# A change to a kernel

A Trainium2 kernel in raw Bass. Each change is traced through the code before it is run; then its result is given, and at the end why.

## The inputs

From the reference program:

~~~python
kernel_name = 'mk_adaln_ffn_d1_seqx_r2_61f93a'
_drawn_inputs = setup_inputs
def setup_inputs(seed: int=0):
    np.random.seed(seed)
    _w = jnp.asarray
    def _rec_inputs():
        import jax
        import jax.numpy as jnp
        _rk = jax.random.key(seed)
        x = -7.109e-05 + 0.9999 * jax.random.normal(jax.random.fold_in(_rk, 1), (8, 512, 2048), jnp.float32)
        _lenS = 512 - jax.random.randint(jax.random.fold_in(_rk, 7), (8,), 0, max(1, 512 // 4) + 1, jnp.int32)
        _lenS2 = 512 - jax.random.randint(jax.random.fold_in(_rk, 8), (8,), 0, max(1, 512 // 4) + 1, jnp.int32)
        itok_B_4_50 = jax.random.randint(jax.random.fold_in(_rk, 11), (8,), 4, 51, jnp.int32)
        return (x, itok_B_4_50)
    x, itok_B_4_50 = _rec_inputs()
    def _L0_cond_setup():
        import jax, jax.numpy as jnp
        import numpy as np
        RANK = 16
        ALPHA = 16.0
        SCALING = ALPHA / RANK
        key = jax.random.key(seed)
        k1, k2, k3, k4 = jax.random.split(key, 4)
        batch, n_tok, d_in, d_out, n_adapters, rank = (8, 1024, 2048, 2048, 64, RANK)
        x = jax.random.normal(k1, (batch, n_tok, d_in), dtype=jnp.float32)
        A = jax.random.normal(k2, (n_adapters, d_out, rank), dtype=jnp.float32) * 0.02
        B = jax.random.normal(k3, (n_adapters, rank, d_in), dtype=jnp.float32)
        adapter_ids = jax.random.randint(k4, (batch,), 0, n_adapters, dtype=jnp.int32)
        return {'x': x, 'A': A, 'B': B, 'adapter_ids': adapter_ids}
    _L0_cond_all = _L0_cond_setup()
    _L0_cond_in = {k: v for k, v in _L0_cond_all.items() if k in ('A', 'B')}
    del _L0_cond_all
    def _L0_ffn_setup():
        import jax, jax.numpy as jnp
        import numpy as np
        BATCH, TOK, DIM, OUT = (4, 1024, 2048, 2048)
        E, R, TOP_K = (8, 16, 2)
        SCALING = 16.0 / R
        key = jax.random.key(seed)
        ks = jax.random.split(key, 6)
        return {'x': jax.random.normal(ks[0], (BATCH, TOK, DIM), dtype=jnp.float32), 'W_base': jax.random.normal(ks[1], (OUT, DIM), dtype=jnp.float32) / np.sqrt(DIM), 'b_base': jax.random.normal(ks[2], (OUT,), dtype=jnp.float32) * 0.01, 'W_gate': jax.random.normal(ks[3], (E, DIM), dtype=jnp.float32) * 0.01, 'A': jax.random.normal(ks[4], (E, R, DIM), dtype=jnp.float32) / np.sqrt(DIM), 'B': jax.random.normal(ks[5], (OUT, OUT // OUT * R * 0 + R), dtype=jnp.float32)[None].repeat(E, 0) * 0.0 + jax.random.normal(ks[5], (E, OUT, R), dtype=jnp.float32) * 0.02}
    _L0_ffn_all = _L0_ffn_setup()
    _L0_ffn_in = {k: v for k, v in _L0_ffn_all.items() if k in ('W_base', 'b_base', 'W_gate', 'A', 'B')}
    del _L0_ffn_all
    return {'x': x, 'itok_B_4_50': itok_B_4_50, 'L0_cond_A': _L0_cond_in['A'], 'L0_cond_B': _L0_cond_in['B'], 'L0_ffn_W_base': _L0_ffn_in['W_base'], 'L0_ffn_b_base': _L0_ffn_in['b_base'], 'L0_ffn_W_gate': _L0_ffn_in['W_gate'], 'L0_ffn_A': _L0_ffn_in['A'], 'L0_ffn_B': _L0_ffn_in['B']}
def setup_inputs(seed=0):
    import zlib
    import numpy as np
    out = dict(_drawn_inputs(seed))
    spreads = {}
    factors = {'L0_ffn_b_base': 8.0}
    for name, (base, spread) in spreads.items():
        noise = np.random.default_rng([zlib.crc32(name.encode()), seed]).standard_normal(out[name].shape)
        drawn = base * np.exp(spread * noise) if base else spread * noise
        out[name] = jnp.asarray(drawn.astype(out[name].dtype))
    for name, factor in factors.items():
        out[name] = (out[name] * factor).astype(out[name].dtype)
    return out
~~~

## The kernel

This version passes the check below.

~~~python
from contextlib import ExitStack
import concourse.bass as bass
from concourse import mybir
F32 = mybir.dt.float32
BF16 = mybir.dt.bfloat16
I32 = mybir.dt.int32
ALU = mybir.AluOpType
ACT = mybir.ActivationFunctionType
AX_X = mybir.AxisListType.X
P = 128
BATCH, TOK, DIM = 8, 512, 2048
RANK = 16
EXPERTS = 8
CH = DIM // P
QUARTERS = 4
QW = DIM // QUARTERS
QC = CH // QUARTERS
STRIPS = 4
SUB = TOK // P
PARTS = 3
HOLD = RANK + EXPERTS
TOP_K = 2
TIE = 2.0 ** -120
EG = EXPERTS * RANK + EXPERTS
QUAD = P // 4
PAIR = 2 * RANK
ROUNDS = BATCH // STRIPS
X_SLOTS = 12
B_SLOTS = 2
Z_SLOTS = 3
WARM_UP = 6
SP_GATHERS, ACT_GATHERS, POOL_GATHERS = (0, 1, 2), (3, 4, 5), (6, 7)
def place(b):
    return 2 * (b % STRIPS) + b // STRIPS
def quarters(b, *which):
    return [(b, q) for q in which]
def chunks(b, first, end):
    return [(b, c) for c in range(first, end)]
STORE_ORDER = (quarters(0, 0, 1, 2) + quarters(1, 0, 1, 2) + quarters(2, 0, 1) + quarters(0, 3) + quarters(1, 3)
               + quarters(2, 2, 3) + [(b, q) for b in range(3, BATCH) for q in range(QUARTERS)])
X_SLOT = {}
X_TURN = {}
for k in range(BATCH * QUARTERS):
    at = divmod(k, QUARTERS)
    X_SLOT[at] = k if k < X_SLOTS else X_SLOT[STORE_ORDER[k - X_SLOTS]]
    X_TURN[at] = 1 if k < X_SLOTS else X_TURN[STORE_ORDER[k - X_SLOTS]] + 1
OUT_ORDER = (chunks(0, 0, 12) + chunks(1, 0, 12) + chunks(2, 0, 8) + chunks(0, 12, 16) + chunks(1, 12, 16)
             + chunks(2, 8, 16) + [(b, c) for b in range(3, BATCH) for c in range(CH)])
OUT_BANK = ([0, 1, 2, 3, 4, 0, 1, 2, 4, 0, 1, 2]
            + [3, 0, 1, 2, 4, 0, 1, 2, 3, 4, 0, 1]
            + [2, 3, 0, 1, 2, 3, 0, 1] + [4, 5, 2, 3] + [0, 1, 4, 5]
            + [4, 5, 0, 1, 2, 3, 4, 5]
            + [0, 1, 2, 3, 4, 5, 0, 1, 2, 3, 4, 5, 0, 1, 2, 3]
            + [4, 5, 0, 1, 4, 5, 0, 1, 2, 3, 4, 5, 0, 1, 2, 3]
            + [(4 + n) % 6 for n in range((BATCH - 5) * CH)])
OUT_NUMBER = {at: n for n, at in enumerate(OUT_ORDER)}
OUT_BEFORE = [max([m for m in range(n) if OUT_BANK[m] == OUT_BANK[n]], default=None) for n in range(BATCH * CH)]
SETS = [(0, 0), (1, 0), (2, 0), (0, 1), (3, 0), (1, 1), (2, 1), (3, 1)]
def adaln_ffn_kernel(nc, xT, ids, A, B, WT, bias, EgT, BeT, fold, spread, block8, rank_desc, ident, out):
    with ExitStack() as ctx:
        def sb(name, shape, dt=F32):
            return ctx.enter_context(nc.sbuf_tensor(name, shape, dt))
        def ps(name):
            return ctx.enter_context(nc.psum_tensor(name, [P, TOK], F32))
        def sem(name):
            return ctx.enter_context(nc.semaphore(name))
        x_sb = sb("x_sb", [P, X_SLOTS, QC, TOK])
        m_sb = sb("m_sb", [P, ROUNDS, QUARTERS, STRIPS, QW])
        w_ring = m_sb[:, 1, :, :, :]
        early = m_sb[:, 0, 2:4, :, :].rearrange("p q s n -> p (q s n)")
        eg_sb = early[:, 0:CH * EG].rearrange("p (c n) -> p c n", c=CH)
        own_at = CH * EG
        own_sb = early[:, own_at:own_at + BATCH * P].rearrange("p (b k r) -> p b k r", b=BATCH, r=RANK)
        ht_at = own_at + BATCH * P
        ht_sb = early[:, ht_at:ht_at + P]
        block8_sb = early[:, ht_at + P:ht_at + 2 * P].rearrange("p (i r) -> p i r", r=RANK)
        desc_at = ht_at + 2 * P
        desc_raw = early[:, desc_at:desc_at + SUB * EXPERTS].rearrange("p (s e) -> p s e", s=SUB)
        lg_at = desc_at + (SUB + 2) * EXPERTS
        lg_sb = early[:, lg_at:lg_at + RANK + 2 * EXPERTS]
        desc2 = early[:, desc_at + SUB * EXPERTS:desc_at + (SUB + 2) * EXPERTS].rearrange("p (k e) -> p k e", k=2)
        a_raw = m_sb[:, 0, 1, :, :].rearrange("p s n -> p (s n)").rearrange("p (b c r) -> p b c r", b=BATCH, c=CH)
        a_sb = sb("a_sb", [P, CH, BATCH, RANK])
        b_raw = sb("b_raw", [P, B_SLOTS, CH, RANK])
        b_sb = sb("b_sb", [P, B_SLOTS, CH, 2, RANK])
        be_sb = sb("be_sb", [P, DIM])
        g_sb = sb("g_sb", [P, QUARTERS, QW])
        bias_sb = sb("bias_sb", [P, CH])
        ids_sb = sb("ids_sb", [1, BATCH], I32)
        fold_raw = sb("fold_raw", [P, ROUNDS, P], BF16)
        fold_sb = sb("fold_sb", [P, ROUNDS, P])
        mask_sb = sb("mask_sb", [P, 2, RANK])
        hd_sb = sb("hd_sb", [P, BATCH, 2, RANK])
        head_sb = sb("head_sb", [P, BATCH, HOLD])
        desc_sb = sb("desc_sb", [P, STRIPS, EXPERTS])
        ident_sb = sb("ident_sb", [P, P])
        bx_sb = sb("bx_sb", [P, TOK])
        z_sb = sb("z_sb", [P, SUB, EXPERTS, RANK])
        zt_sb = sb("zt_sb", [P, Z_SLOTS, TOK])
        ties = sb("ties", [P, STRIPS, EXPERTS, EXPERTS])
        shift_sb = sb("shift_sb", [P, SUB, EXPERTS])
        exp_sb = sb("exp_sb", [P, SUB, EXPERTS])
        apart = sb("apart", [P, SUB, EXPERTS, EXPERTS])
        goes_first = apart
        ahead = sb("ahead", [P, SUB, EXPERTS, EXPERTS])
        rank_sb = sb("rank_sb", [P, SUB, EXPERTS])
        kept = sb("kept", [P, SUB, EXPERTS])
        route = sb("route", [P, SUB, EXPERTS])
        top = sb("top", [P, SUB])
        total = sb("total", [P, SUB])
        share = sb("share", [P, SUB])
        out_ps = [ps(f"out_ps{i}") for i in range(4)]
        g_ps = [ps(f"g_ps{i}") for i in range(2)]
        bx_ps = ps("bx_ps")
        tok_ps = ps("tok_ps")
        out_bank = out_ps + g_ps
        m_bank = [out_ps] * 4 + [g_ps + [tok_ps, bx_ps]] + [out_ps] * 3
        hl_ps = tok_ps[:, 0:EG]
        h_ps = bx_ps[:, 0:P]
        head_ps = tok_ps[:, 0:BATCH * (RANK + 2 * EXPERTS)].rearrange("p (b h) -> p b h", b=BATCH)
        hold_ps = tok_ps[:, 0:SUB * HOLD].rearrange("p (s h) -> p s h", s=SUB)
        ids_loaded = sem("ids_loaded")
        a_loaded = sem("a_loaded")
        a_pooled = sem("a_pooled")
        be_loaded = sem("be_loaded")
        eg_loaded = sem("eg_loaded")
        consts_loaded = sem("consts_loaded")
        ident_loaded = sem("ident_loaded")
        b_loaded = [sem(f"b_loaded{i}") for i in range(B_SLOTS)]
        b_ready = sem("b_ready")
        a_dve = sem("a_dve")
        a_act = sem("a_act")
        w_loaded = [sem(f"w_loaded{i}") for i in range(QUARTERS)]
        x_loaded = [sem(f"x_loaded{i}") for i in range(X_SLOTS)]
        x_stored = [sem(f"x_stored{i}") for i in range(X_SLOTS)]
        w_used = sem("w_used")
        warm_ready = sem("warm_ready")
        desc_step = sem("desc_step")
        tables_ready = sem("tables_ready")
        own_ready = sem("own_ready")
        hl_done = sem("hl_done")
        ht_ready = sem("ht_ready")
        lg_ready = sem("lg_ready")
        h_done = sem("h_done")
        hd_ready = sem("hd_ready")
        head_done = sem("head_done")
        head_ready = sem("head_ready")
        g_ready = sem("g_ready")
        m_done = sem("m_done")
        m_ready = sem("m_ready")
        bx_done = sem("bx_done")
        bx_ready = sem("bx_ready")
        hold_done = sem("hold_done")
        step = sem("step")
        shifted = sem("shifted")
        exp_ready = sem("exp_ready")
        z_ready = sem("z_ready")
        zt_done = sem("zt_done")
        zt_ready = sem("zt_ready")
        out_done = sem("out_done")
        out_ready = sem("out_ready")
        N_CONSTS = 6
        block = ctx.enter_context(nc.Block())
        def gather_a(eng, b, loaded):
            index = eng.value_load(ids_sb[0:1, b:b + 1], min_val=0, max_val=A.shape[0] - 1)
            p = place(b)
            eng.dma_start(a_raw[:, p:p + 1, :, :], A[bass.ds(index, 1)].rearrange("a p c r -> p a c r")).then_inc(loaded, 16)
        def pack_a(s, copy):
            part = slice(s * QC, (s + 1) * QC)
            return copy(a_sb[:, part, :, :], a_raw[:, :, part, :].rearrange("p b c r -> p c b r"))
        def x_chunk(b, c):
            return x_sb[:, X_SLOT[b, c // QC], c % QC, :]
        @block.sync
        def _(sp):
            sp.dma_start(ids_sb[:, :], ids).then_inc(ids_loaded, 16)
            def load_w(q, s):
                if q > 0:
                    sp.wait_ge(w_used, (q - 1) * QUARTERS + s + 1)
                sp.dma_start(w_ring[:, s, :, :], WT[q, s]).then_inc(w_loaded[s], 16)
            load_w(0, 0)
            sp.wait_ge(ids_loaded, 16)
            for b in SP_GATHERS:
                gather_a(sp, b, a_loaded)
            for s in range(1, QUARTERS):
                load_w(0, s)
            def load_b(b):
                slot = b % B_SLOTS
                index = sp.value_load(ids_sb[0:1, b:b + 1], min_val=0, max_val=B.shape[0] - 1)
                if b >= B_SLOTS:
                    sp.wait_ge(b_ready, b - B_SLOTS + 1)
                sp.dma_start(b_raw[:, slot:slot + 1, :, :], B[bass.ds(index, 1)].rearrange("a p c r -> p a c r")).then_inc(b_loaded[slot], 16)
            def load_x(b, q):
                sp.dma_start(x_sb[:, X_SLOT[b, q], :, :], xT[b, q]).then_inc(x_loaded[X_SLOT[b, q]], 16)
            sp.dma_start(eg_sb, EgT).then_inc(eg_loaded, 16)
            load_w(1, 0)
            sp.dma_start(be_sb[:, :], BeT).then_inc(be_loaded, 16)
            load_w(1, 1)
            load_b(0)
            load_x(0, 0)
            load_w(1, 2)
            load_x(0, 1)
            load_w(1, 3)
            load_x(0, 2)
            load_w(2, 0)
            load_x(0, 3)
            load_w(2, 1)
            load_b(1)
            load_x(1, 0)
            load_w(2, 2)
            load_x(1, 1)
            load_w(2, 3)
            load_x(1, 2)
            load_x(1, 3)
            load_w(3, 0)
            load_b(2)
            load_x(2, 0)
            load_w(3, 1)
            load_x(2, 1)
            load_w(3, 2)
            load_x(2, 2)
            load_w(3, 3)
            load_x(2, 3)
            stores = [0] * X_SLOTS
            def store(b, q, pieces=(QC,)):
                slot = X_SLOT[b, q]
                c = 0
                for n in pieces:
                    sp.wait_ge(out_ready, OUT_NUMBER[b, q * QC + c + n - 1] + 1)
                    sp.dma_start(out[b, q, :, c:c + n, :], x_sb[:, slot, c:c + n, :]).then_inc(x_stored[slot], 16)
                    c += n
                    stores[slot] += 1
            def refill(k):
                slot = X_SLOT[STORE_ORDER[k]]
                b, q = divmod(k + X_SLOTS, QUARTERS)
                sp.wait_ge(x_stored[slot], 16 * X_TURN[STORE_ORDER[k]])
                if q == 0:
                    load_b(b)
                load_x(b, q)
            REFILLS = BATCH * QUARTERS - X_SLOTS
            for k, (b, q) in enumerate(STORE_ORDER):
                if k == BATCH * QUARTERS - 1:
                    store(b, q, (QC // 2,) + (1,) * (QC // 2))
                elif b >= BATCH - 2:
                    store(b, q, (QC // 2,) * 2)
                else:
                    store(b, q)
                if 0 < k <= REFILLS:
                    refill(k - 1)
            for slot in range(X_SLOTS):
                sp.wait_ge(x_stored[slot], 16 * stores[slot])
        @block.gpsimd
        def _(pool):
            pool.wait_ge(ids_loaded, 16)
            for b in POOL_GATHERS:
                gather_a(pool, b, a_pooled)
            pool.wait_ge(consts_loaded, 16 * N_CONSTS)
            pool.tensor_copy(fold_sb[:, :, :], fold_raw[:, :, :]).then_inc(tables_ready, 1)
            for k in range(2):
                pool.tensor_copy(desc2[:, k, :], desc_raw[:, 0, :]).then_inc(desc_step, 1)
            pool.wait_ge(desc_step, 2)
            doubled = desc2.rearrange("p k e -> p (k e)")
            for s in range(STRIPS):
                pool.tensor_copy(desc_sb[:, s, :], doubled[:, EXPERTS - 2 * s:2 * EXPERTS - 2 * s]).then_inc(desc_step, 1)
            for b in range(BATCH):
                slot = b % B_SLOTS
                pool.wait_ge(b_loaded[slot], 16 * (b // B_SLOTS + 1))
                if b >= B_SLOTS:
                    pool.wait_ge(bx_done, b - B_SLOTS + 1)
                pool.tensor_copy(b_sb[:, slot, :, :, :], b_raw[:, slot, :, :].unsqueeze(2).to_broadcast([P, CH, 2, RANK])).then_inc(b_ready, 1)
        @block.scalar
        def _(act):
            act.wait_ge(ids_loaded, 16)
            for b in ACT_GATHERS:
                gather_a(act, b, a_loaded)
            act.dma_start(ident_sb[:, :], ident).then_inc(ident_loaded, 16)
            act.dma_start(bias_sb[:, :], bias).then_inc(consts_loaded, 16)
            act.dma_start(fold_raw[0:PARTS * QUAD, :, :], fold).then_inc(consts_loaded, 16)
            act.dma_start(fold_raw[PARTS * QUAD:P, :, :], fold[0:QUAD]).then_inc(consts_loaded, 16)
            act.dma_start(block8_sb, block8).then_inc(consts_loaded, 16)
            act.dma_start(desc_raw, rank_desc).then_inc(consts_loaded, 16)
            act.dma_start(lg_sb[:, 0:RANK], spread).then_inc(consts_loaded, 16)
            act.wait_ge(a_loaded, 16 * (BATCH - len(POOL_GATHERS)))
            act.wait_ge(a_pooled, 16 * len(POOL_GATHERS))
            for s in (1, 3):
                pack_a(s, lambda o, i: act.activation(o, i, ACT.Copy)).then_inc(a_act, 1)
            def copy_g(q):
                act.wait_ge(w_used, (q + 1) * QUARTERS)
                act.activation(g_sb[:, q, :], g_ps[q % 2][:, :], ACT.Copy).then_inc(g_ready, 1)
            def copy_m(q, g):
                n = SETS.index((q, g))
                act.wait_ge(m_done, n + 1)
                for s in range(STRIPS):
                    act.activation(m_sb[:, g, q, s, :], m_bank[n][s][:, :], ACT.Copy).then_inc(m_ready, 1)
            def copy_bx(b):
                act.wait_ge(bx_done, b + 1)
                if b > 0:
                    act.wait_ge(hold_done, b)
                act.activation(bx_sb[:, :], bx_ps[:, :], ACT.Copy).then_inc(bx_ready, 1)
            def exp(b):
                act.wait_ge(shifted, b + 1)
                act.activation(exp_sb[:, :, :], shift_sb[:, :, :], ACT.Exp).then_inc(exp_ready, 1)
            def copy_zt(b):
                act.wait_ge(zt_done, b + 1)
                act.activation(zt_sb[:, b % Z_SLOTS, :], bx_ps[:, :], ACT.Copy).then_inc(zt_ready, 1)
            copy_g(0)
            copy_m(0, 0)
            copy_g(1)
            copy_m(1, 0)
            copy_bx(0)
            exp(0)
            copy_g(2)
            copy_zt(0)
            copy_bx(1)
            copy_m(2, 0)
            exp(1)
            copy_zt(1)
            copy_bx(2)
            copy_m(0, 1)
            exp(2)
            copy_zt(2)
            copy_g(3)
            copy_m(3, 0)
            copy_bx(3)
            copy_m(1, 1)
            exp(3)
            copy_zt(3)
            copy_bx(4)
            copy_m(2, 1)
            exp(4)
            copy_zt(4)
            copy_bx(5)
            copy_m(3, 1)
            exp(5)
            copy_zt(5)
            for b in range(6, BATCH):
                copy_bx(b)
                exp(b)
                copy_zt(b)
        @block.vector
        def _(dve):
            for t in range(SUB):
                dve.memset(z_sb[:, t, :, :], 0.0).then_inc(warm_ready, 1)
            dve.wait_ge(a_loaded, 16 * (BATCH - len(POOL_GATHERS)))
            dve.wait_ge(a_pooled, 16 * len(POOL_GATHERS))
            for s in (0, 2):
                pack_a(s, dve.tensor_copy).then_inc(a_dve, 1)
            dve.wait_ge(ident_loaded, 16)
            dve.tensor_copy(own_sb, ident_sb[:, :].rearrange("p (b r) -> p b r", b=BATCH).unsqueeze(2).to_broadcast(
                [P, BATCH, P // RANK, RANK])).then_inc(own_ready, 1)
            dve.wait_ge(consts_loaded, 16 * N_CONSTS)
            dve.tensor_reduce(mask_sb[:, :, :], block8_sb.rearrange("p (i e) r -> p e r i", e=2), AX_X, ALU.add).then_inc(
                tables_ready, 1)
            pairs = [P, STRIPS, EXPERTS, EXPERTS]
            dve.wait_ge(desc_step, 2 + STRIPS)
            dve.tensor_tensor(goes_first[:, :, :, :], desc_sb[:, :, :].unsqueeze(2).to_broadcast(pairs),
                              desc_sb[:, :, :].unsqueeze(3).to_broadcast(pairs), ALU.is_gt).then_inc(desc_step, 1)
            dve.wait_ge(desc_step, 3 + STRIPS)
            dve.tensor_scalar(ties[:, :, :, :], goes_first[:, :, :, :], -TIE, None, ALU.mult).then_inc(tables_ready, 1)
            dve.wait_ge(hl_done, 1)
            dve.tensor_copy(ht_sb, hl_ps[:, 0:P]).then_inc(ht_ready, 1)
            for k in range(2):
                dve.tensor_scalar(lg_sb[:, RANK + k * EXPERTS:RANK + (k + 1) * EXPERTS], hl_ps[:, P:EG], 0.5, None, ALU.mult).then_inc(lg_ready, 1)
            dve.wait_ge(h_done, 1)
            dve.wait_ge(tables_ready, 2)
            dve.tensor_tensor(hd_sb[:, :, :, :],
                              h_ps.rearrange("p (b r) -> p b r", b=BATCH).unsqueeze(2).to_broadcast([P, BATCH, 2, RANK]),
                              mask_sb[:, :, :].unsqueeze(1).to_broadcast([P, BATCH, 2, RANK]), ALU.mult).then_inc(hd_ready, 1)
            dve.wait_ge(head_done, 1)
            dve.tensor_copy(head_sb[:, :, 0:RANK], head_ps[:, :, 0:RANK]).then_inc(head_ready, 1)
            turned = RANK + EXPERTS
            stride = ROUNDS * (RANK + 2 * EXPERTS) - 2
            by_strip = tok_ps[:, turned:turned + STRIPS * stride].rearrange("p (s k) -> p s k", s=STRIPS)
            head_by_strip = head_sb[:, :, :].rearrange("p (s g) h -> p s g h", g=ROUNDS)
            for g in range(ROUNDS):
                at = g * (RANK + 2 * EXPERTS)
                dve.tensor_copy(head_by_strip[:, :, g, RANK:HOLD], by_strip[:, :, at:at + EXPERTS]).then_inc(head_ready, 1)
            def wide(x):
                return x.unsqueeze(2).to_broadcast([P, SUB, EXPERTS])
            N_STEPS = 8
            def routing(b):
                count = [0]
                def then(ins):
                    count[0] += 1
                    ins.then_inc(step, 1)
                    dve.wait_ge(step, b * N_STEPS + count[0])
                dve.wait_ge(hold_done, b + 1)
                logits = hold_ps[:, :, RANK:HOLD]
                square = [P, SUB, EXPERTS, EXPERTS]
                then(dve.tensor_reduce(top[:, :], logits, AX_X, ALU.max))
                dve.tensor_tensor(shift_sb[:, :, :], logits, wide(top[:, :]), ALU.subtract).then_inc(shifted, 1)
                dve.wait_ge(shifted, b + 1)
                then(dve.tensor_tensor(apart[:, :, :, :], shift_sb[:, :, :].unsqueeze(2).to_broadcast(square),
                                       shift_sb[:, :, :].unsqueeze(3).to_broadcast(square), ALU.subtract))
                then(dve.tensor_tensor(ahead[:, :, :, :], apart[:, :, :, :],
                                       ties[:, b % STRIPS, :, :].unsqueeze(1).to_broadcast(square), ALU.is_gt))
                then(dve.tensor_reduce(rank_sb[:, :, :], ahead[:, :, :, :], AX_X, ALU.add))
                dve.wait_ge(exp_ready, b + 1)
                then(dve.scalar_tensor_tensor(out=kept[:, :, :], in0=rank_sb[:, :, :], scalar=float(TOP_K), in1=exp_sb[:, :, :],
                                              op0=ALU.is_lt, op1=ALU.mult))
                then(dve.tensor_reduce(total[:, :], kept[:, :, :], AX_X, ALU.add))
                then(dve.reciprocal(share[:, :], total[:, :]))
                then(dve.tensor_tensor(route[:, :, :], kept[:, :, :], wide(share[:, :]), ALU.mult))
                assert count[0] == N_STEPS
                if b > 0:
                    dve.wait_ge(zt_done, b)
                for t in range(SUB):
                    dve.tensor_tensor(z_sb[:, t, :, :],
                                      hold_ps[:, t, 0:RANK].unsqueeze(1).to_broadcast([P, EXPERTS, RANK]),
                                      route[:, t, :].unsqueeze(2).to_broadcast([P, EXPERTS, RANK]), ALU.mult).then_inc(z_ready, 1)
            def finish(b, first, end):
                for c in range(first, end):
                    n = OUT_NUMBER[b, c]
                    dve.wait_ge(out_done, n + 1)
                    x = x_chunk(b, c)
                    dve.scalar_tensor_tensor(out=x, in0=out_bank[OUT_BANK[n]][:, :], scalar=bias_sb[:, c:c + 1], in1=x,
                                             op0=ALU.add, op1=ALU.add).then_inc(out_ready, 1)
            dve.wait_ge(tables_ready, 3)
            routing(0)
            finish(0, 0, 8)
            routing(1)
            finish(0, 8, 12)
            finish(1, 0, 4)
            routing(2)
            finish(1, 4, 12)
            finish(2, 0, 8)
            finish(0, 12, 16)
            finish(1, 12, 16)
            routing(3)
            finish(2, 8, 16)
            for b in range(3, BATCH - 1):
                first = 4 if b < 5 else 5
                finish(b, 0, first)
                routing(b + 1)
                finish(b, first, CH)
            finish(BATCH - 1, 0, CH)
        @block.tensor
        def _(pe):
            pe.wait_ge(warm_ready, SUB)
            warm = z_sb[:, :, :, :].rearrange("p t e r -> p (t e r)")
            for n in range(WARM_UP):
                pe.matmul(out_ps[0][:, :], warm[:, 0:P], warm, start=True, stop=True)
            def multiply_w(q, s):
                if q >= 2 and s == 0:
                    pe.wait_ge(g_ready, q - 1)
                pe.wait_ge(w_loaded[s], 16 * (q + 1))
                if q == 0:
                    pe.wait_ge(a_act if s % 2 else a_dve, s // 2 + 1)
                for i in range(QC):
                    c = s * QC + i
                    mm = pe.matmul(g_ps[q % 2][:, :], a_sb[:, c, :, :].rearrange("p b r -> p (b r)"), w_ring[:, s, i, :], start=(c == 0), stop=(c == CH - 1))
                mm.then_inc(w_used, 1)
            def multiply_m(q, g):
                n = SETS.index((q, g))
                pe.wait_ge(g_ready, q + 1)
                part = slice(q * QW, (q + 1) * QW)
                for s in range(STRIPS):
                    rows = slice(s * QUAD, (s + 1) * QUAD)
                    pe.matmul(m_bank[n][s][:, :], fold_sb[rows, g, :], g_sb[rows, q, :], start=True, stop=False)
                for s in range(STRIPS):
                    for i in range(STRIPS):
                        rows = slice(i * QUAD, (i + 1) * QUAD)
                        j = (i + s) % STRIPS
                        mm = pe.matmul(m_bank[n][s][j * QUAD:(j + 1) * QUAD, :],
                                       hd_sb[rows, ROUNDS * s + g, :, :].rearrange("p e r -> p (e r)"), be_sb[rows, part],
                                       start=False, stop=True)
                mm.then_inc(m_done, 1)
            def multiply_b(b):
                for q in range(QUARTERS):
                    pe.wait_ge(x_loaded[X_SLOT[b, q]], 16 * X_TURN[b, q])
                pe.wait_ge(b_ready, b + 1)
                if b > 0:
                    pe.wait_ge(zt_ready, b)
                for c in range(CH):
                    j = c % STRIPS
                    pair = b_sb[:, b % B_SLOTS, c, :, :].rearrange("p k r -> p (k r)")
                    mm = pe.matmul(bx_ps[QUAD * j:QUAD * (j + 1), :], pair, x_chunk(b, c), start=(c < STRIPS), stop=(c >= CH - STRIPS))
                mm.then_inc(bx_done, 1)
            def multiply_head(b):
                pe.wait_ge(bx_ready, b + 1)
                if b > 0:
                    pe.wait_ge(z_ready, SUB * b)
                for t in range(SUB):
                    mm = pe.matmul(hold_ps[:, t, :], bx_sb[:, t * P:(t + 1) * P], head_sb[:, place(b), :], start=True, stop=True)
                mm.then_inc(hold_done, 1)
            def turn_z(b):
                for t in range(SUB):
                    pe.wait_ge(z_ready, b * SUB + t + 1)
                    mm = pe.transpose(bx_ps[:, t * P:(t + 1) * P], z_sb[:, t, :, :].rearrange("p e r -> p (e r)"), ident_sb[:, :])
                mm.then_inc(zt_done, 1)
            def outputs_left(b, c):
                pe.wait_ge(out_ready, OUT_NUMBER[b, c] + 1)
            def set_copied(q, g, strips=STRIPS):
                pe.wait_ge(m_ready, STRIPS * SETS.index((q, g)) + strips)
            def multiply_out(b, first, end):
                for c in range(first, end):
                    n = OUT_NUMBER[b, c]
                    if c == 0:
                        pe.wait_ge(zt_ready, b + 1)
                    if OUT_BEFORE[n] is not None:
                        pe.wait_ge(out_ready, OUT_BEFORE[n] + 1)
                    pe.matmul(out_bank[OUT_BANK[n]][:, :], m_sb[:, b // STRIPS, c // QC, b % STRIPS, (c % QC) * P:(c % QC + 1) * P],
                              zt_sb[:, b % Z_SLOTS, :], start=True, stop=True).then_inc(out_done, 1)
            def multiply_out_behind(q, g, b, first):
                for k in range(STRIPS):
                    assert OUT_BANK[OUT_NUMBER[b, first + k]] == k
                    set_copied(q, g, k + 1)
                    multiply_out(b, first + k, first + k + 1)
            for s in range(QUARTERS):
                multiply_w(0, s)
            multiply_w(1, 0)
            pe.wait_ge(eg_loaded, 16)
            for c in range(CH):
                mm = pe.matmul(hl_ps, a_sb[:, c, :, :].rearrange("p b r -> p (b r)"), eg_sb[:, c, :], start=(c == 0), stop=(c == CH - 1))
            mm.then_inc(hl_done, 1)
            multiply_w(1, 1)
            pe.wait_ge(ht_ready, 1)
            pe.transpose(h_ps, ht_sb, ident_sb[:, :]).then_inc(h_done, 1)
            pe.wait_ge(own_ready, 1)
            pe.wait_ge(lg_ready, 2)
            for b in range(BATCH):
                own = own_sb[:, b, :, :].rearrange("p k r -> p (k r)")
                mm = pe.matmul(head_ps[:, b, :], own, lg_sb, start=True, stop=True)
            mm.then_inc(head_done, 1)
            multiply_w(1, 2)
            pe.wait_ge(be_loaded, 16)
            pe.wait_ge(hd_ready, 1)
            multiply_m(0, 0)
            multiply_w(1, 3)
            multiply_w(2, 0)
            set_copied(0, 0)
            multiply_m(1, 0)
            multiply_w(2, 1)
            multiply_b(0)
            multiply_w(2, 2)
            pe.wait_ge(head_ready, 1 + ROUNDS)
            multiply_head(0)
            multiply_w(2, 3)
            turn_z(0)
            multiply_w(3, 0)
            set_copied(1, 0)
            multiply_out(0, 0, 4)
            pe.wait_ge(g_ready, 3)
            multiply_out(0, 4, 8)
            multiply_b(1)
            outputs_left(0, 7)
            multiply_m(2, 0)
            multiply_head(1)
            multiply_w(3, 1)
            set_copied(2, 0)
            multiply_out(0, 8, 12)
            turn_z(1)
            multiply_w(3, 2)
            multiply_out(1, 0, 4)
            multiply_b(2)
            outputs_left(1, 3)
            multiply_m(0, 1)
            multiply_head(2)
            multiply_out(1, 4, 5)
            multiply_out_behind(0, 1, 1, 5)
            multiply_out(1, 9, 12)
            turn_z(2)
            multiply_w(3, 3)
            multiply_out(2, 0, 4)
            outputs_left(1, 9)
            pe.wait_ge(z_ready, 3 * SUB)
            pe.wait_ge(zt_ready, 3)
            multiply_m(3, 0)
            multiply_out(2, 4, 8)
            set_copied(3, 0)
            multiply_out(0, 12, 16)
            multiply_out(1, 12, 16)
            multiply_b(3)
            outputs_left(1, 13)
            multiply_m(1, 1)
            multiply_head(3)
            multiply_out(2, 8, 10)
            multiply_out_behind(1, 1, 2, 10)
            turn_z(3)
            multiply_out(2, 14, 16)
            for b in (3, 4):
                multiply_out(b, 0, 4)
                multiply_b(b + 1)
                outputs_left(b, 3)
                multiply_m(b - 1, 1)
                multiply_head(b + 1)
                multiply_out(b, 4, 6)
                multiply_out_behind(b - 1, 1, b, 6)
                multiply_out(b, 10, 13)
                turn_z(b + 1)
                multiply_out(b, 13, 16)
            for b in range(5, BATCH - 1):
                multiply_out(b, 0, 4)
                multiply_b(b + 1)
                multiply_out(b, 4, 5)
                multiply_head(b + 1)
                multiply_out(b, 5, 13)
                turn_z(b + 1)
                multiply_out(b, 13, 16)
            multiply_out(BATCH - 1, 0, CH)
def kernel(x, itok_B_4_50, L0_cond_A, L0_cond_B, L0_ffn_W_base, L0_ffn_b_base, L0_ffn_W_gate, L0_ffn_A, L0_ffn_B):
    import ml_dtypes
    import numpy as np
    import concourse.bacc as bacc
    from concourse.bass_utils import run_bass_kernel_spmd
    def lay(a):
        return np.ascontiguousarray(a)
    x, W = np.asarray(x), np.asarray(L0_ffn_W_base)
    eye, rank_eye = np.eye(P, dtype=np.float32), np.eye(RANK, dtype=np.float32)
    arrays = {
        "xT": lay(x.reshape(BATCH, TOK, QUARTERS, QC, P).transpose(0, 2, 4, 3, 1)),
        "ids": lay(np.asarray(itok_B_4_50).reshape(1, BATCH)),
        "A": lay(np.asarray(L0_cond_A).reshape(-1, P, CH, RANK)),
        "B": lay(np.asarray(L0_cond_B).reshape(-1, RANK, CH, P).transpose(0, 3, 2, 1)),
        "WT": lay(W.reshape(QUARTERS, QW, P, QUARTERS, QC).transpose(0, 3, 2, 4, 1)),
        "bias": lay(np.asarray(L0_ffn_b_base).reshape(CH, P).T),
        "EgT": lay(np.concatenate([np.asarray(L0_ffn_A).reshape(EXPERTS * RANK, P, CH),
                                   np.asarray(L0_ffn_W_gate).reshape(EXPERTS, P, CH)]).transpose(1, 2, 0)),
        "BeT": lay(np.asarray(L0_ffn_B).transpose(0, 2, 1).reshape(EXPERTS * RANK, DIM)),
        "fold": lay(np.tile(np.eye(QUAD, dtype=np.float32).reshape(QUAD, ROUNDS, 1, RANK), (PARTS, 1, EXPERTS, 1)).reshape(
            PARTS * QUAD, ROUNDS, P).astype(ml_dtypes.bfloat16)),
        "spread": lay(np.tile(rank_eye * 0.5, (BATCH, 1))),
        "block8": lay(np.kron(np.eye(EXPERTS, dtype=np.float32), np.ones((RANK, RANK), np.float32)).reshape(P, EXPERTS, RANK)),
        "rank_desc": lay(np.broadcast_to(np.arange(EXPERTS, 0, -1, dtype=np.float32), (P, SUB, EXPERTS))),
        "ident": eye,
    }
    nc = bacc.Bacc("TRN2", target_bir_lowering=False, num_devices=1)
    args = [nc.dram_tensor(name, a.shape, mybir.dt.from_np(a.dtype), kind="ExternalInput").ap()
            for name, a in arrays.items()]
    out = nc.dram_tensor("out", (BATCH, QUARTERS, P, QC, TOK), F32, kind="ExternalOutput").ap()
    adaln_ffn_kernel(nc, *args, out)
    r = run_bass_kernel_spmd(nc, [arrays], core_ids=[0])
    got = r.results[0]["out"].reshape(BATCH, QUARTERS, P, QC, TOK)
    return lay(got.transpose(0, 4, 1, 3, 2).reshape(BATCH, TOK, DIM))
~~~

## The check

Each version is built for the chip and then run in the instruction-level simulator with its race detector on. The run must end, and the outputs must be finite and agree with the reference within bounds. A version can fail by a data race, a semaphore race, a deadlock, NaN or inf, wrong values, a read of memory that it has not written, or a refusal by the build. The simulator fills memory that was never written with NaN and refuses most reads of bytes that still belong to an earlier tile.

## Change 1, to the kernel above

~~~diff
--- before.py
+++ after.py
@@ -453,9 +453,11 @@
                 n = SETS.index((q, g))
                 pe.wait_ge(g_ready, q + 1)
                 part = slice(q * QW, (q + 1) * QW)
-                for s in range(STRIPS):
-                    rows = slice(s * QUAD, (s + 1) * QUAD)
-                    pe.matmul(m_bank[n][s][:, :], fold_sb[rows, g, :], g_sb[rows, q, :], start=True, stop=False)
+                for j in range(STRIPS):
+                    for s in range(STRIPS):
+                        rows = slice(s * QUAD, (s + 1) * QUAD)
+                        cols = slice(j * QUAD, (j + 1) * QUAD)
+                        pe.matmul(m_bank[n][s][cols, :], fold_sb[rows, g, cols], g_sb[rows, q, :], start=True, stop=False)
                 for s in range(STRIPS):
                     for i in range(STRIPS):
                         rows = slice(i * QUAD, (i + 1) * QUAD)
~~~

### Trace

1. The single hunk is in `multiply_m`. The four fold matmuls, one per strip `s`, each K=32, M=128 and N=512 into `m_bank[n][s][:, :]`, become sixteen. `j` is the outer loop and `s` the inner; each matmul is K=32, M=32 and N=512 into `m_bank[n][s][cols, :]`, with stationary `fold_sb[rows, g, cols]` and moving `g_sb[rows, q, :]`. Flags stay `start=True, stop=False`. No semaphore, wait or allocation changes.

2. Shapes and legality. At j=0, s=0: stationary [32, 32], moving [32, 512], output partitions 0..31. At j=1, s=2: stationary partitions 64..95, columns 32..63, output partitions 32..63 of bank entry 2. At j=3, s=3: stationary partitions 96..127, output 96..127. All starts are 0, 32, 64 or 96. Each output is 512 fp32, one 2 KiB bank. The stationary is 32 adjacent columns of an fp32 tile and the moving operand is also fp32. Legal.

3. Coverage and values. Is every (bank, quadrant) filled once? The pairs (j, s) run over 4 × 4, so bank entry s receives quadrants 0, 1, 2, 3. Partition m = 32j + r gets the sum over k of `fold_sb[32s+k, g, 32j+r] * g_sb[32s+k, q, :]`. The M=128 form gave that same product at partition m. Nothing is lost or doubled.

4. Does the `start=True` at j=1 erase what j=0 set in the same bank? The Trainium skill (PSUM) says that a first matmul clears bits, not data, over the 2 KiB bank times the 32-partition quadrants written. For s=0, j=1 clears quadrant 1 of bank entry 0 only; quadrant 0 keeps its set bits. `multiply_b` relies on the same scope: c=0..3 all start in `bx_ps`, one quadrant each, and c=4 then accumulates into quadrant 0. A whole-bank clear would lose the c=0 product there. The suspicion closes.

5. Do the accumulations find set bits? With s=0, i=0..3 reaches quadrants 0..3 of bank entry 0. With s=2, i=1 gives j=3. With s=3, i=0 gives j=3 and i=3 gives j=2. All sixteen fold starts are issued before the first of them, and TensorE matmuls start and complete in program order by the skill's TensorE page. Every accumulation uses `start=False` on a quadrant whose 512 columns were just set, so it adds. Each quadrant sees one start and one `stop=True`.

6. Can two row tiles hit one bank × quadrant together, which the PSUM page warns raises a collision? Number the folds 4j+s and the accumulations 16+4s+i. Quadrant j of bank entry s is next written by i=(j-s) mod 4, at distance 16+3s+i-4j. First case j=0, s=0: i=0, distance 16, same row tile. Middle case j=2, s=1: i=1, distance 12. Tightest case j=3, s=0: i=3, distance 7. The earlier form had fold s at position s and its accumulation at 4+4s+i, so s=0, i=1 was 5 apart. The new gap is not smaller. Within the fold loop, neighbours differ in both row tile and bank; when j advances, the same bank returns with the same row tile s, four matmuls later. The following accumulation loop, with neighbouring row tiles in different quadrants of one bank, is unchanged. Finite spacing is not a proof for silicon, but this hazard is made no tighter.

7. Are the destination banks free? For n=0 they are `out_ps`, whose only earlier use is by the warm-up matmuls, in `out_ps[0]`. Set (1,0) follows `set_copied(0, 0)`, m_ready ≥ 4. Set (2,0) follows `outputs_left(0, 7)`. Set (3,0) uses g_ps, tok_ps and bx_ps, after `outputs_left(1, 9)`, `z_ready` ≥ 12, `zt_ready` ≥ 3, and inside the function `g_ready` ≥ 4. These waits stand before all sixteen writes, so the union of bytes written has the same guards.

8. Sources. `g_sb[:, q, :]` is ordered by `pe.wait_ge(g_ready, q + 1)`. For `fold_sb`, Pool copies it before its six `desc_step` increments; DVE waits for `desc_step` 6 and later increments `hd_ready`, on which PE waits before `multiply_m(0, 0)`. The new slices tile the same bytes.

9. Completion. `mm` is still the last accumulation (s=3, i=3), so `m_done` rises once per set, to 8 at the end. `copy_m` waits n+1 and matmuls complete in order, so all sixteen folds are covered. The new `j` is reassigned in the second loop before use, and `n`, `part` are untouched. No deadlock path appears.

10. Weighing. No fault was found; the change costs PE time only. The riskiest new access is the start at j≥1 into a bank with open quadrants, closed by the bank × quadrant clearing scope and by `start=(c < STRIPS)` in `multiply_b`. The forecast is a pass.

Verdict before the run: it passes the check (chance of passing: 93 in 100).

### Result

The version failed with a data race.

~~~text
PsumBankConflict: PSUM bank conflict (core 0): PE WRITE(out_ps0) and the earlier PE WRITE(out_ps0) both use PSUM bank 0, partitions 32-63, and nothing orders them: the earlier instruction is PE instruction #64 and engine PE is only synchronized with PE instructions through #47. PSUM collision: two Tensor Engine matmuls from different row tiles (stationary operands at SBUF partitions 0 and 32, tiling mode 32x32) write the same PSUM bank quadrant (partitions 32-63 and 32-63) without ordering. The PE array runs different row tiles of one tiling mode concurrently; on trn2 this is NRT error 1004 (PSUM_COLLISION) at 4 or more fp32 columns per matmul and silently wrong sums at 1-2 columns.
Prior Instruction I-1180 :  PE Matmult out=[dt.float32@out_ps0_set+16384:[[512, 32], [1, 512]]] in=[dt.float32@g_sb_set:[[2048, 32], [1, 512]], dt.float32@fold_sb_set+32:[[256, 32], [1, 32]]] start_tensor_calc=True stop_tensor_calc=False tile_size=(32, 32) tile_position=(0, 32) 
Current Instruction I-1193 :  PE Matmult out=[dt.float32@out_ps0_set+16384:[[512, 32], [1, 512]]] in=[dt.float32@be_sb_set+65536:[[2048, 32], [1, 512]], dt.float32@hd_sb_set+8192:[[256, 32], [1, 32]]] start_tensor_calc=False stop_tensor_calc=True tile_size=(32, 32) tile_position=(32, 32) 
~~~

## Trying a fix

The message pairs I-1180, the fold with s=0, j=1, and I-1193, the accumulation with s=0, i=1. They sit at places 4 and 17 in `multiply_m`, 13 apart, and both write `out_ps0` partitions 32-63, from row tiles 0 and 32. The new `cols` slices put the folds into mode 32x32, which the accumulations already use; the old M=128 folds were not in that mode. Step 6 counted distances, but distance orders nothing: the earlier fold is #64 and PE is synchronized only through #47. The clash recurs wherever i=(j-s) mod 4 differs from s, in every set. The repair is to supply a completion wait between the two loops. One increment on the last fold covers all sixteen, since matmuls complete in order. Moving `rows` would change the operands.

~~~diff
--- before.py
+++ after.py
@@ -147,4 +147,5 @@
         head_ready = sem("head_ready")
         g_ready = sem("g_ready")
+        fold_done = sem("fold_done")
         m_done = sem("m_done")
         m_ready = sem("m_ready")
@@ -458,5 +459,7 @@
                         rows = slice(s * QUAD, (s + 1) * QUAD)
                         cols = slice(j * QUAD, (j + 1) * QUAD)
-                        pe.matmul(m_bank[n][s][cols, :], fold_sb[rows, g, cols], g_sb[rows, q, :], start=True, stop=False)
+                        mm = pe.matmul(m_bank[n][s][cols, :], fold_sb[rows, g, cols], g_sb[rows, q, :], start=True, stop=False)
+                mm.then_inc(fold_done, 1)
+                pe.wait_ge(fold_done, n + 1)
                 for s in range(STRIPS):
                     for i in range(STRIPS):
~~~

The wait places every fold write before the first accumulation. Sets are issued in `SETS` order, so `fold_done` reaches n+1 exactly at set n and 8 at the end; PE waits only on work it has already issued, so no deadlock arises. Accumulations within a set use distinct bank quadrants, and later users of the banks follow copies that waited on `m_done`. One semaphore is added. The remaining risk is a conflict the first one hid. Chance of passing: 93 in 100.

The patched version passed the check.

The pass bears out the cause: the wait on `fold_done` cures the race and keeps all sixteen 32-column folds; the patched version was not run on a chip. It gives up any overlap between the two loops. That is slightly more order than needed: the first accumulation, s=0 and i=0, writes a quadrant folded from its own row tile. The wait sits inside `multiply_m`, so it serves all eight sets and no other place needs mending.

## Why change 1 failed

The deciding rule is in the message and in the Trainium skill's PSUM page: different row tiles of one tiling mode must not write one bank quadrant unordered. Before the change the folds also preceded accumulations from other row tiles, with no wait between them. They had 128 columns, so their tiling mode differed from the accumulations', and the check accepted them.

The page reports error 1004 for such writes from 4 fp32 columns, and these have 512. It makes the hazard real, but whether writes 13 matmuls apart overlap was not run.

The trace in hindsight. Step 6 asked the right question and closed it wrongly: "this hazard is made no tighter". It never compared tiling modes, on which the row-tile rule turns. Step 1 had recorded M falling from 128 to 32, and the code gives the accumulations a [32, 32] stationary from `hd_sb[rows, ROUNDS * s + g, :, :]`, a shape that the trace never listed. Listing tile size, row tile and bank quadrant for both loops shows the pair. The distances 16, 12 and 7 recount correctly, but the first two join writes from one row tile, and none of them is an ordering.

Step 5 leaned on "start and complete in program order". That order lets one increment on the last fold cover the rest, but it does not keep two row tiles from running at once. Step 10 ranked the clearing scope as riskiest, where the loss of the mode difference was. Step 4, on the clearing scope, holds.

To carry over. When a change alters the rows or the columns of a row-tiled matmul, recompute its tile size and check whether it now shares a tiling mode with a matmul from another row tile that writes the same PSUM bank quadrant. If it does, look for a wait between them and do not count instructions as an ordering.
